# A change to a kernel

A Trainium2 kernel in raw Bass for eight cores. Each change is traced through the code before it is run; then its result is given, and at the end why.

## The inputs

From the reference program:

~~~python
kernel_name = 'mk_prb_d1_jaxref_2048_7d9f79'
def setup_inputs(seed: int = 0):
    np.random.seed(seed)
    _w = jnp.asarray
    def _L0_attn_setup():
        import jax, jax.numpy as jnp
        import numpy as np
        C = 8.0
        B, S, D = (4, 4096, 2048)
        key = jax.random.key(seed)
        k1, k2, k3, k4 = jax.random.split(key, 4)
        x = jax.random.normal(k1, (B, S, D), dtype=jnp.float32)
        std = 1.0 / np.sqrt(D)
        Wa = jax.random.normal(k2, (D, D), dtype=jnp.float32) * std
        Wx = jax.random.normal(k3, (D, D), dtype=jnp.float32) * std
        ba = jnp.zeros((D,), dtype=jnp.float32)
        bx = jnp.zeros((D,), dtype=jnp.float32)
        u = jax.random.uniform(k4, (D,), minval=0.9, maxval=0.999, dtype=jnp.float32)
        Lam = -jnp.log(u ** (-1.0 / C) - 1.0)
        return {'x': x, 'Wa': Wa, 'Wx': Wx, 'ba': ba, 'bx': bx, 'Lam': Lam}
    _L0_attn_in = _L0_attn_setup()
    def _L0_ffn_setup():
        import jax, jax.numpy as jnp
        import numpy as np
        RANK = 64
        SCALING = 1.0 / RANK
        TEMPERATURE = 1.0
        key = jax.random.key(seed)
        k_x, k_a, k_b, k_w = jax.random.split(key, 4)
        B_, S, D = (4, 2048, 2048)
        E, R, O = (8, RANK, 2048)
        x = jax.random.normal(k_x, (B_, S, D), dtype=jnp.float32)
        A = jax.random.normal(k_a, (E, R, D), dtype=jnp.float32) * (1.0 / np.sqrt(D))
        Bw = jax.random.normal(k_b, (E, O, R), dtype=jnp.float32) * 0.02
        Wr = jax.random.normal(k_w, (E, D), dtype=jnp.float32) * (1.0 / np.sqrt(D))
        br = jnp.zeros((E,), dtype=jnp.float32)
        return {'x': x, 'A': A, 'B': Bw, 'Wr': Wr, 'br': br}
    _L0_ffn_in = _L0_ffn_setup()
    _d = {
        "L0_attn_x": _L0_attn_in["x"],
        "L0_attn_Wa": _L0_attn_in["Wa"],
        "L0_attn_Wx": _L0_attn_in["Wx"],
        "L0_attn_ba": _L0_attn_in["ba"],
        "L0_attn_bx": _L0_attn_in["bx"],
        "L0_attn_Lam": _L0_attn_in["Lam"],
        "L0_ffn_A": _L0_ffn_in["A"],
        "L0_ffn_B": _L0_ffn_in["B"],
        "L0_ffn_Wr": _L0_ffn_in["Wr"],
        "L0_ffn_br": _L0_ffn_in["br"],
    }
    _x0 = _d["L0_attn_x"]
    _d["L0_attn_x"] = jax.random.normal(jax.random.fold_in(jax.random.key(seed), 1), (8, 2048, 2048), dtype=_x0.dtype)
    del _x0
    return _d
~~~

## The kernel

This version passes the check below. Parts that the changes do not touch are left out, as marked.

~~~python
import numpy as np
from contextlib import ExitStack
import concourse.bass as bass
import concourse.mybir as mybir
from concourse.bass_utils import run_bass_kernel_spmd
F32 = mybir.dt.float32
BF16 = mybir.dt.bfloat16
F16 = mybir.dt.float16
AF = mybir.ActivationFunctionType
ALU = mybir.AluOpType
AX = mybir.AxisListType.X
S = 2048
D = 2048
EPS = 1e-5
XS = 128.0
class Sem:
# ... lines 17 to 21 left out
    def up(self, *key, by=1):
        self.n += by
        self.at[key] = self.n
        return self.h
    def __getitem__(self, key):
        key = key if isinstance(key, tuple) else (key,)
# ... lines 28 to 32 left out
    def wait_ge(self, *marks):
        for sem, v in marks:
            if self.met.get(id(sem), 0) < v:
                self.met[id(sem)] = v
                self.e.wait_ge(sem.h, v)
# ... lines 38 to 42 left out
SOURCE = {"P1": "A11", "P2": "A12", "P6": "S2", "P5": "S1", "P7": "S3",
          "P3": "S4", "P4": "A22"}
XD, WB, YB0 = 16, 6, 7
# ... lines 46 to 70 left out
ITEMS = items()
NP = len(ITEMS)
AT = {it: q for q, it in enumerate(ITEMS)}
def roles():
    out = {}
    r = {"S1": 4, "A11": 5, "A21": 0, "S2": 1, "A12": 2, "A22": 3}
    for c in range(2):
        out[c, -2] = {"A11": WB, "A12": r["S1"], "A21": r["S2"], "A22": r["A12"]}
        out[c, -1] = {"A11": r["A11"], "A12": r["A21"], "A21": r["A22"], "A22": YB0}
        for u in EU:
            e = out[c, u]
            e["S1"], e["S2"] = e["A22"], e["A11"]
        r = {"A11": r["A11"], "A12": r["S2"], "A21": r["A22"], "A22": r["S1"],
             "S1": r["A21"], "S2": r["A12"]}
        for u in range(UNITS):
            out[c, u] = r
            if u < UNITS - 1:
                r = {"A11": r["S1"], "A12": r["A11"], "A21": r["A21"],
                     "A22": r["S2"], "S1": r["A12"], "S2": r["A22"]}
    for p in out.values():
# ... lines 91 to 96 stand in the diff
    before, after = {}, {}
    def put(where, q, *step):
        where.setdefault(q, []).append(step)
    for c in range(2):
        put(before, AT[c, -1, "P7"], "router", c, 0)
        put(before, AT[c, -1, "P3"], "gates", c, 0)
        put(before, AT[c, -2, "P4"], "router", c, 1)
# ... lines 104 to 120 left out
        for kt in range(8):
# ... lines 122 to 137 left out
def plan():
    steps = []
    add = steps.append
    before, after = extras()
    def item(q):
        add(("combine", q + LA + 1))
        steps.extend(before.get(q, ()))
        add(("product", q))
        add(("prep", q + LA))
# ... lines 147 to 155 stand in the diff
    for u in EU:
# ... lines 157 to 189 stand in the diff
        if kt == 3:
            add(("prep", 3))
            add(("post", 0))
        if kt == 5:
            add(("prep", 4))
            add(("post", 1))
    add(("product", 3))
# ... lines 197 to 224 stand in the diff
    nc = bass.Bass("TRN2", target_bir_lowering=False)
    def din(name, shape, dt=F32):
        return nc.dram_tensor(name, shape, dt, kind="ExternalInput").ap()
    xin = din("x", [S, D])
    xT = din("xT", [D, S])
# ... lines 230 to 243 left out
    def sem(name):
        return Sem(top.enter_context(nc.semaphore(name)), name, marks, known)
    def sb(name, shape, dt=F32):
        return top.enter_context(nc.sbuf_tensor(name, shape, dt))
    ident = sb("identf", [128, 128])
    ones = sb("onesf", [128, 128])
# ... lines 250 to 255 left out
    epsb = sb("epsb", [128, 2])
    wrhl = sb("wrhl", [128, 512], BF16)
    car = sb("car", [128, 16])
    st6 = sb("st6", [128, 24])
    mv = sb("mv", [128, 16])
    sd = sb("sd", [128, 8])
    rs = sb("rs", [128, 8])
# ... lines 263 to 274 left out
    xs = [sb(f"xs{j}", [128, 8192], F16) for j in range(7)]
# ... lines 276 to 281 left out
    bank = [top.enter_context(nc.psum_tensor(f"pb{j}", [128, 512], F32))
            for j in range(8)]
    cst_in = sem("cst_in")
    wr_in = sem("wr_in")
    id_in = sem("id_in")
# ... lines 287 to 292 stand in the diff
    slot_in = [[sem(f"slot_in{j}_{h}") for h in range(2)] for j in range(7)]
    bt_in = [sem(f"bt_in{j}") for j in range(2)]
    hg_in = [sem(f"hg_in{j}") for j in range(NR)]
    hg_out = [sem(f"hg_out{j}") for j in range(2)]
    y_out = [sem(f"y_out{j}") for j in range(4)]
    pe_stat, pe_made, pe_spread, pe_gate, pe_prod, pe_y = (
        sem(n) for n in ("pe_stat", "pe_made", "pe_spread", "pe_gate", "pe_prod", "pe_y"))
    act_x, act_g, act_w, act_r = (sem(n) for n in ("act_x", "act_g", "act_w", "act_r"))
    pool_x, pool_g, pool_w = (sem(n) for n in ("pool_x", "pool_g", "pool_w"))
    dve_s, dve_x, dve_g, dve_w, dve_r = (
        sem(n) for n in ("dve_s", "dve_x", "dve_g", "dve_w", "dve_r"))
    steps = plan()
    def ks(kt):
        return slice(kt * 128, kt * 128 + 128)
# ... lines 307 to 310 left out
    def xc(j, kt, lo=False):
# ... lines 312 to 315 left out
    def source(tb, n):
        return ch[n][:] if tb else x32(1 if n < 8 else 3, n % 8)
    wb = [w[:] for w in wf] + [aux[:], btb[:].bitcast(F32)]
    auxh = [half(aux, o) for o in range(2)]
    T = [half(pa, i) for i in range(5)]
    BMT = T[0]
    DIAG = [[pa[:, 512 + 512 * w + 128 * i:640 + 512 * w + 128 * i] for i in range(4)]
# ... lines 323 to 325 left out
        "p (s w n) -> p s w n", s=2, w=2) for i in range(2)]
    sign16 = T[4].bitcast(BF16)
# ... lines 328 to 333 stand in the diff
    AB, IB, SB = [ch[j] for j in (2, 3, 4, 5)], [ch[j] for j in (6, 6, 7, 8)], ch[9:13]
    HT = {(0, 0): T[0], (1, 0): T[1], (0, 1): T[2], (1, 1): T[3], (2, 1): ch[6][:],
          (3, 1): ch[7][:], (2, 0): ch[8][:], (3, 0): ch[9][:]}
    LG, GX = (ch[10], ch[11]), (ch[12], ch[13])
    SG = [ch[14][:].bitcast(BF16), ch[15][:].bitcast(BF16)]
    def rt(c, hp, blk):
        j = blk if c or hp == 7 else blk % 2
        return (ch[14][:], ch[15][:], T[3], T[4])[j], rt_in[j]
# ... lines 342 to 352 left out
    def tiles(first, step, n=2):
# ... lines 354 to 357 left out
    def split_source(m):
        first, slots = SPLITS[m]
# ... lines 360 to 366 left out
    def g4b(t):
        return bass.AP(t, 0, [[4, 128], [1, 4], [0, 8]])
    def g4s(t, o):
        return bass.AP(t, o, [[32, 128], [8, 4]])
# ... lines 371 to 373 left out
    def split_of(c, j, kt):
        if c:
# ... lines 376 to 383 stand in the diff
                6: (source(1, kt + 8), dve_x["norm", 1, kt + 8]),
                5: (source(1, kt), dve_x["first T1", kt]), 1: (source(1, kt), dve_x["first T2", kt])}[j]
# ... lines 386 to 394 left out
    def weight_source(c, u, name):
        src = SOURCE[name]
# ... lines 397 to 401 left out
    def sync_program(sync):
        q = Eng(sync)
        def load(c, u, name, key=None):
# ... lines 405 to 416 left out
        def prep(i):
# ... lines 418 to 456 left out
        def post(i):
# ... lines 458 to 486 left out
        for step in steps:
            k, a = step[0], step[1:]
            if k == "constants":
                sync.dma_start(ones[:], on_d).then_inc(cst_in.up("ones", by=16), 16)
            elif k == "x load":
# ... lines 492 to 497 stand in the diff
                s, m = a
                hh, kt, slots = s // 8, s % 8, SPLITS[m][1]
                q.wait_ge(act_x["pair", s, m], pool_x["pair", s, m])
                for n, j in enumerate(slots):
                    sync.dma_start(xd[j, :, kt, :, hh * 256:hh * 256 + 256],
                                   PAIR[m % 2][:, n]).then_inc(
                        pair_out[m % 2][n].up(s, m, by=16), 16)
            elif k == "reload":
# ... lines 506 to 508 left out
                if h == 1 and j in (0, 4, 5, 6):
                    q.wait_ge(dve_r["row", 0, j, 7])
                sync.dma_start(xs[j][:, h * 4096:h * 4096 + 4096],
                               xd[j, :, h * 4:h * 4 + 4].rearrange("p k w n -> p (k w n)")
                               ).then_inc(slot_in[j][h].up(j, by=16), 16)
# ... lines 514 to 522 left out
            elif k == "prep":
                prep(*a)
            elif k == "post":
                post(*a)
# ... lines 527 to 529 left out
    def tensor_program(tensor):
        q = Eng(tensor)
        def router(c, tb):
            if c:
                q.wait_ge(dve_r["y", 0, 7, tb])
            else:
                q.wait_ge(*split_of(0, 3, 7), act_x["router"], dve_x["router"])
            parts = [(0 if kt < 8 else 4, kt) for kt in range(16)] if tb == 0 else \
                [(j, kt) for kt in range(16) for j in ((5, 0) if kt < 8 else (6,))]
            for n, (j, kt) in enumerate(parts):
                q.wait_ge(*split_of(c, j, kt % 8))
                for lo in (False, True):
                    g = n % 4
                    mm = tensor.matmul(bank[RB[tb]][32 * g:32 * g + 32, :],
                                       wrhl[:, kt * 32:kt * 32 + 32], xc(j, kt % 8, lo),
                                       start=(n < 4 and not lo), stop=(n >= len(parts) - 4 and lo),
                                       skip_group_check=True, tile_position=(0, 32 * g))
            mm.then_inc(pe_gate.up("router", c, tb), 1)
        def y(i):
# ... lines 549 to 552 left out
            for o in range(2):
# ... lines 554 to 556 left out
                for tb in range(2):
# ... lines 558 to 564 left out
                    for n, (w, m) in enumerate(((bh, mh), (bh, ml), (bl, mh))):
                        mm = tensor.matmul(bank[YB[blk]][:], w, m,
                                           start=(kb == 0 and n == 0), stop=(kb == 3 and n == 2),
                                           skip_group_check=True)
# ... lines 569 to 594 left out
        def product(i):
# ... lines 596 to 610 left out
            for kt in range(8):
                q.wait_ge(*split_of(c, j, kt))
                for n, (w, lo_x) in enumerate(((hi, False), (hi, True), (lo, False))):
                    mm = tensor.matmul(bank[b][:], w[:, ks(kt)], xc(j, kt, lo_x),
                                       start=(start and kt == 0 and n == 0),
                                       stop=(stop and kt == 7 and n == 2),
                                       skip_group_check=True)
            mm.then_inc(pe_prod.up(i), 1)
        made, earlier_made = 0, {}
# ... lines 620 to 637 stand in the diff
                if made < 3:
                    q.wait_ge(dve_x["norm", 1, 15], dve_x["signs"])
                else:
                    q.wait_ge(*earlier_made[made % 3])
                j, plus, minus = MADE[name]
                for src, sign in ((plus, 1), (minus, -1)):
                    q.wait_ge(*split_of(0, src, kt))
                    for lo in (False, True):
                        mm = tensor.matmul(bank[b][:], SIGN[sign], xc(src, kt, lo),
                                           start=(sign == 1 and not lo),
                                           stop=(sign == -1 and lo), skip_group_check=True)
                mm.then_inc(pe_made.up(name, kt), 1)
                earlier_made[made % 3] = split_of(0, j, kt)
                made += 1
            elif k == "spread":
                hh, w = a
                q.wait_ge(dve_x["diagonals", hh], cst_in["ones"])
                if w:
                    q.wait_ge(act_x["spread", hh])
                else:
                    q.wait_ge(dve_x["n", 7] if hh else dve_r["add", 0, -2, "P3"])
                for i in range(4):
                    mm = tensor.matmul(bank[SCB][:, ks(i)], ones[:], DIAG[w][i],
                                       start=True, stop=True, skip_group_check=True)
                mm.then_inc(pe_spread.up(hh, w), 1)
            elif k == "router":
                router(*a)
            elif k == "gates":
# ... lines 666 to 669 left out
                for j in range(4):
                    mm = tensor.matmul(bank[GB[tb]][:, j * 8:j * 8 + 8], LG[tb][:, ks(j)],
                                       selr[:], start=True, stop=True, skip_group_check=True)
                mm.then_inc(pe_gate.up("logits", c, tb), 1)
            elif k == "gated":
# ... lines 675 to 677 left out
                for j in range(4):
                    mm = tensor.matmul(bank[GB[n % 2]][:, ks(j)], GX[n % 2][:, ks(j)], ident[:],
                                       start=True, stop=True, skip_group_check=True)
                mm.then_inc(pe_gate.up("rows", c, n), 1)
            elif k == "product":
                product(*a)
    def scalar_program(scalar):
        q = Eng(scalar)
        def split(j, kt, src):
            scalar.activation(xc(j, kt), src, AF.Copy).then_inc(
                act_x.up("hi", j, kt), 1)
        def sig(c, u, blk, src, bias, ht):
            dst = (IB if u % 2 else AB)[blk]
            scalar.activation(dst[:], src, AF.Sigmoid, bias=bias[:, ht:ht + 1],
                              scale=1.0 / XS).then_inc(act_r.up("sig", c, u, blk), 1)
        def copy(i):
            c, u, name = ITEMS[i]
            q.wait_ge(pe_prod[i])
            if u < 0:
                e = u + 2
                dst = {"P1": T[e], "P6": T[2 + e], "P7": ch[6 + e][:], "P4": ch[8 + e][:]}[name]
                if c and name == "P6" and e:
                    q.wait_ge(dve_r["out", 0, 7, 2])
                elif c and name == "P7":
                    q.wait_ge(dve_r["scan", 0, 7, 1 + e])
                elif c and name == "P4":
                    q.wait_ge(y_out[0][0, 7] if e else dve_r["scan", 0, 7, 3])
                elif name == "P4":
                    q.wait_ge(*split_of(0, 3, 7))
            else:
                dst, v, last = {"P1": (S1B, u - 1, "P7"), "P6": (S2B, u - 1, "P3"),
                                "P7": (S1B, u, "P2")}[name]
                dst = dst[:]
                if v >= 0:
# ... lines 712 to 714 left out
            scalar.activation(dst, bank[u % 2][:], AF.Copy).then_inc(
                act_r.up("copy", c, u, name), 1)
        def post(i):
# ... lines 718 to 723 left out
            bias = bx if isx else ba
            h1, h2 = hp, hp + 8
            if not isx and name == "P2":
                q.wait_ge(dve_r["add", c, u, "P2"], id_in["ident"])
# ... lines 728 to 737 left out
            if isx and name == "P6":
                for blk in range(4):
                    q.wait_ge(act_r["square", c, hp, blk])
                    scalar.activation(SB[blk][:], SB[blk][:], AF.Sqrt, scale=-1.0,
                                      bias=1.0).then_inc(act_r.up("root", c, hp, blk), 1)
# ... lines 743 to 767 left out
            if not isx and name == "P4":
                for blk, ht in ((0, h1), (3, h2), (1, h1), (2, h2)):
                    q.wait_ge(act_r["sig", c, u, blk], act_x["decay"])
                    scalar.activation(AB[blk][:], AB[blk][:], AF.Exp,
                                      scale=cng[:, ht:ht + 1]).then_inc(
# ... lines 773 to 782 left out
        for step in steps:
            k, a = step[0], step[1:]
            if k == "constants":
                scalar.dma_start(T[4][:, 0:128], wr_d).then_inc(wr_in.up("wr", by=16), 16)
                for t, d, name in ((lam, lam_d, 0), (selr, sel_d, 0), (brb, brb_d, 0),
                                   (ba, ba_d, 0), (bx, bx_d, 0), (ident, id_d, "ident")):
                    scalar.dma_start(t[:], d).then_inc(id_in.up(name, by=16), 16)
                q.wait_ge(id_in["ident"])
                scalar.activation(cng[:], lam[:], AF.Exp, scale=-1.0).then_inc(act_x.up("e"), 1)
                q.wait_ge(act_x["e"])
                scalar.activation(lam[:], cng[:], AF.Ln, bias=1.0).then_inc(act_x.up("ln"), 1)
                q.wait_ge(act_x["ln"])
                scalar.activation(cng[:], lam[:], AF.Copy, scale=-8.0).then_inc(
# ... lines 796 to 819 stand in the diff
                j, kt = a
                src, mark = split_tile(j, kt)
                q.wait_ge(mark)
                if j == 1:
                    q.wait_ge(*split_of(0, 0, kt))
                split(j, kt, src)
            elif k == "made":
# ... lines 827 to 829 left out
                if name == "X3":
                    q.wait_ge(*split_of(0, 4, kt))
# ... lines 832 to 838 stand in the diff
                                      AF.Sqrt, bias=epsb[:, 0:1]).then_inc(act_x.up("sd", hh), 1)
            elif k == "spread":
                hh, w = a
                if w == 0:
# ... lines 843 to 845 left out
                    scalar.activation(BMT, bank[SCB][:], AF.Copy).then_inc(
                        act_x.up("spread", hh), 1)
# ... lines 848 to 854 stand in the diff
                    q.wait_ge(pe_made["X3", 7])
                row = 1024 + n // 4 * 128
                scalar.dma_start(T[n % 5], xin[row:row + 128, n % 4 * 512:n % 4 * 512 + 512]
                               ).then_inc(st_in[n % 5].up("later", n, by=16), 16)
            elif k == "land":
# ... lines 860 to 866 left out
                for tb in range(2):
                    col = 1024 + tb * 512 + hh * 256
                    src = xT[:, col:col + 256].rearrange("(h k p) n -> k p h n", h=2, k=8)
                    scalar.dma_start(tiles(2 * tb, 1), src[kt]).then_inc(
# ... lines 871 to 879 left out
            elif k == "router":
                c, tb = a
                q.wait_ge(pe_gate["router", c, tb])
                if c:
                    q.wait_ge(y_out[1 + tb][0, 7])
                else:
                    q.wait_ge(*split_of(0, 3, 7))
                scalar.activation(LG[tb][:], bank[RB[tb]][:], AF.Copy).then_inc(
                    act_g.up("logits", c, tb), 1)
            elif k == "gates":
                q.wait_ge(dve_g["ls", *a])
                scalar.activation(g_ex[:], g_ls[:], AF.Exp).then_inc(act_g.up("exp", *a), 1)
            elif k == "gated":
# ... lines 893 to 896 left out
                if n >= 2:
                    q.wait_ge(hg_out[n % 2][c, n - 2])
                elif c:
                    q.wait_ge(dve_r["out", 0, 7, n])
                else:
                    q.wait_ge(*split_of(0, 3, 7))
                scalar.activation(half(sg, 0), HT[kb, tb], AF.Copy).then_inc(
                    act_g.up("hi", c, n), 1)
                q.wait_ge(act_g["hi", c, n], pool_g["lo", c, n])
                o = hgd[c, kb].rearrange("p (w t n) -> p w t n", w=2, t=2)[:, :, tb, :]
                scalar.dma_start(o, sg.rearrange("p (w n) -> p w n", w=2)).then_inc(
                    hg_out[n % 2].up(c, n, by=16), 16)
            elif k == "prep":
                i = a[0]
                if i >= NP:
# ... lines 912 to 915 left out
                if name[0] == "H":
                    kb = int(name[1])
                    q.wait_ge(*[hg_out[m % 2][c, m] for m in range(8) if GATED[m][1] == kb])
# ... lines 919 to 924 stand in the diff
            elif k == "post":
                post(*a)
    def vector_program(vector):
        q = Eng(vector)
        def add(i):
            c, u, name = ITEMS[i]
            if u < 0:
                e = u + 2
                t = {"P2": T[e], "P7": ch[6 + e][:], "P3": T[2 + e]}[name]
                q.wait_ge(pe_prod[AT[c, u, "P5"] if name == "P7" else i],
                          act_r["copy", c, u, {"P2": "P1", "P7": "P7", "P3": "P6"}[name]])
                vector.tensor_tensor(t, t, bank[2 + e][:], ALU.add).then_inc(
                    dve_r.up("add", c, u, name), 1)
                return
            isx = u % 2
            s, b, blk = {"P2": (S1B, C_, 0), "P7": (S1B, C_, 3), "P3": (S2B, C_, 1)}[name]
            dst = (IB if isx else AB)[blk]
            hp = u // 2
            q.wait_ge(pe_prod[AT[c, u, "P5"] if name == "P7" else i],
                      act_r["copy", c, u, {"P2": "P1", "P7": "P7", "P3": "P6"}[name]])
            if isx and hp == 0:
                q.wait_ge(*gating_done(c))
            if isx and name == "P3":
                q.wait_ge(dve_r["scan", c, hp, 0])
            elif hp > 0 or c:
                q.wait_ge(dve_r["scan", *before(c, hp), 1 if isx and name == "P2" else blk])
            vector.tensor_tensor(dst[:], s[:], bank[b][:], ALU.add).then_inc(
                dve_r.up("add", c, u, name), 1)
# ... lines 953 to 975 left out
        def scan(c, hp, blk):
            row, tb = blk // 2, blk % 2
# ... lines 978 to 1008 left out
        def post(i):
# ... lines 1010 to 1047 left out
            vector.tensor_tensor(wb[r["S1"]], wb[r["A21"]], wb[r["A22"]], ALU.add).then_inc(
                dve_w.up("S1", c, u), 1)
# ... lines 1050 to 1052 left out
            vector.tensor_tensor(wb[r["S3"]], wb[r["A11"]], wb[r["A21"]], ALU.subtract).then_inc(
                dve_w.up("S3", c, u), 1)
        def combine(i):
# ... lines 1056 to 1060 left out
            if name == "P6":
# ... lines 1062 to 1076 left out
                q.wait_ge(dve_w["S1", c, u], wb_in[r["A11"]]["A11", c, u])
# ... lines 1078 to 1085 left out
        def build(s, kk):
            if kk == 0:
                hh = s // 8
                q.wait_ge(land_in[0]["land", s], land_in[1]["land", s], act_x["spread", hh])
# ... lines 1090 to 1092 left out
                vector.tensor_tensor(all_tiles, all_tiles, all_scales, ALU.mult).then_inc(
                    dve_x.up("n", s), 1)
            elif kk == 2:
                q.wait_ge(dve_x["n", s], act_x["pair", s, 0], pool_x["pair", s, 0])
                vector.tensor_tensor(tiles(0, 2), tiles(2, 1), tiles(0, 2), ALU.subtract
                                     ).then_inc(dve_x.up("T1 T3", s), 1)
                q.wait_ge(dve_x["T1 T3", s], act_x["pair", s, 1], pool_x["pair", s, 1])
                vector.tensor_tensor(LT[3], LT[3], LT[0], ALU.subtract).then_inc(
                    dve_x.up("T2", s), 1)
# ... lines 1102 to 1115 stand in the diff
            if k == "constants":
                vector.memset(epsb[:, 0:1], EPS).then_inc(dve_x.up("eps0"), 1)
                vector.memset(epsb[:, 1:2], EPS / XS ** 2).then_inc(dve_x.up("eps"), 1)
                vector.memset(wrhl[:], 0.0).then_inc(dve_x.up("router zero"), 1)
                q.wait_ge(id_in["ident"])
                vector.tensor_copy(SIGN[1], ident[:]).then_inc(dve_x.up("sign"), 1)
                vector.tensor_scalar(SIGN[-1], ident[:], -1.0, None, ALU.mult).then_inc(
                    dve_x.up("signs"), 1)
                q.wait_ge(wr_in["wr"], act_x["router"])
                vector.tensor_tensor(wr_view(8), wr_src, wr_view(0), ALU.subtract).then_inc(
# ... lines 1126 to 1144 stand in the diff
            elif k == "split" and a[0] == 6 and a[1] % 2:
                kt = a[1]
                q.wait_ge(act_x["hi", 6, kt])
                vector.tensor_tensor(xc(6, kt, True), source(1, kt + 8), xc(6, kt), ALU.subtract
                                     ).then_inc(dve_x.up("lo", 6, kt), 1)
            elif k == "T1":
                kt = a[0]
                q.wait_ge(dve_x["norm", 1, kt], dve_x["norm", 0, kt])
                vector.tensor_tensor(source(1, kt), source(1, kt), source(0, kt), ALU.subtract
                                     ).then_inc(dve_x.up("first T1", kt), 1)
            elif k == "T2":
                kt = a[0]
                q.wait_ge(dve_x["norm", 1, kt + 8], *split_of(0, 5, kt))
                vector.tensor_tensor(source(1, kt), source(1, kt + 8), source(1, kt), ALU.subtract
                                     ).then_inc(dve_x.up("first T2", kt), 1)
            elif k == "made":
                name, kt = a
                j = MADE[name][0]
                q.wait_ge(pe_made[name, kt], act_x["hi", j, kt])
                if name == "X3":
                    q.wait_ge(*split_of(0, 4, kt))
                vector.tensor_tensor(xc(j, kt, True), bank[TMPB[made % 3]][:], xc(j, kt),
                                     ALU.subtract).then_inc(dve_x.up("lo", j, kt), 1)
                made += 1
# ... lines 1169 to 1175 stand in the diff
                    q.wait_ge(*[done["pair", 7, m] for m in (2, 3) for done in (act_x, pool_x)])
                else:
                    q.wait_ge(act_x["sd", 1])
                    vector.reciprocal(rs[:], sd[:]).then_inc(dve_x.up("rs"), 1)
                for i in range(4):
                    o = 4 * hh + 8 * (i // 2) + 2 * (i % 2)
                    vector.tensor_scalar(DIAG[0][i], ident[:], mv[:, o:o + 1], float(D),
                                         ALU.mult, ALU.mult).then_inc(
                        dve_x.up("mean diagonal", hh, i), 1)
                q.wait_ge(dve_x["rs"])
                for i in range(4):
                    vector.tensor_scalar(DIAG[1][i], ident[:], rs[:, 4 * hh + i:4 * hh + i + 1],
                                         XS * D, ALU.mult, ALU.mult).then_inc(
# ... lines 1189 to 1193 left out
            elif k == "rows":
                c, n = a
                tb, kb = GATED[n]
                gv = bass.AP(g_g[tb], 2 * kb, [[32, 128], [8, 4], [1, 2], [0, 64]])
                q.wait_ge(dve_g["gates", c, tb])
                if n > 1:
                    q.wait_ge(pe_gate["rows", c, n - 2])
                elif c:
                    q.wait_ge(dve_r["sx", 0, 7, 3], y_out[3][0, 7])
                else:
                    q.wait_ge(*split_of(0, 3, 7))
                vector.tensor_copy(GX[n % 2].rearrange("p (j e r) -> p j e r", j=4, e=2), gv
                                   ).then_inc(dve_g.up("rows", c, n), 1)
            elif k == "gated":
                c, n = a
                tb, kb = GATED[n]
                u, name = ((-2, "P2"), (-1, "P2"), (-2, "P3"), (-1, "P3"), (-2, "P4"), (-1, "P4"),
                           (-2, "P7"), (-1, "P7"))[n]
                q.wait_ge(act_r["copy", c, u, "P4"] if name == "P4" else dve_r["add", c, u, name])
# ... lines 1213 to 1220 stand in the diff
            elif k == "post":
                post(*a)
    def gates(vector, q, c, tb):
        gb = GB[tb]
        q.wait_ge(pe_gate["logits", c, tb], id_in["ident"])
        vector.scalar_tensor_tensor(g_lt[:], bank[gb][:, 0:32], 1.0 / XS, brb[:], ALU.mult,
# ... lines 1227 to 1235 left out
        vector.reciprocal(g_rc[:], g_sm[:]).then_inc(dve_g.up("rc", c, tb), 1)
        q.wait_ge(dve_g["rc", c, tb])
        vector.tensor_tensor(g4(g_pr), g4(g_ex), g4b(g_rc), ALU.mult).then_inc(
# ... lines 1239 to 1254 left out
        vector.tensor_tensor(g_c1[:], g_c1[:], g_c2[:], ALU.mult).then_inc(
            dve_g.up("c", c, tb), 1)
        q.wait_ge(dve_g["c", c, tb])
        vector.scalar_tensor_tensor(g_g[tb][:], g_pr[:], 1.0 / (64.0 * XS), g_c1[:], ALU.mult,
                                    ALU.mult).then_inc(dve_g.up("gates", c, tb), 1)
    def pool_program(pool):
        q = Eng(pool)
        def less(dst, src, hi, mark, *key_of):
# ... lines 1263 to 1274 stand in the diff
                    continue
                q.wait_ge(act_x["hi", j, kt])
                if j == 1:
                    q.wait_ge(*split_of(0, 0, kt))
                less(xc(j, kt, True), split_tile(j, kt)[0], xc(j, kt), pool_x, "lo", j, kt)
            elif k == "build":
                s, kk = a
                for m in {1: (0, 1), 3: (2, 3)}.get(kk, ()):
                    q.wait_ge(act_x["pair", s, m])
# ... lines 1284 to 1312 left out
    with nc.Block("all") as blk:
        @blk.sync
        def _(sync):
            sync_program(sync)
        @blk.tensor
        def _(tensor):
            tensor_program(tensor)
        @blk.scalar
        def _(scalar):
            scalar_program(scalar)
        @blk.vector
        def _(vector):
            vector_program(vector)
        @blk.gpsimd
        def _(gpsimd):
# ... lines 1328 to 1379 left out
~~~

## The check

Each version is built for the chip and then run in the instruction-level simulator with its race detector on. The run must end, and the outputs must be finite and agree with the reference within bounds. A version can fail by a data race, a semaphore race, a deadlock, NaN or inf, wrong values, a read of memory that it has not written, or a refusal by the build. The simulator fills memory that was never written with NaN and refuses most reads of bytes that still belong to an earlier tile. The race detector takes semaphore waits and drains, with what follows from them, as order. Queue order serves between TensorE's matmuls and transposes, except in the row-tile case below; on another engine it does not order a compute instruction's write after an earlier compute instruction's read, whatever the distance. It also counts as data races, when nothing orders them, two engines on one PSUM bank and 32-partition quadrant, reads included; two matmuls from different row tiles of one tiling mode into one bank and quadrant; and two Pool instructions in which different Q7 cores both read or both write the same 16 partitions, the cores being counted from each operand's start partition. A wait on an engine's compute instruction covers its earlier compute instructions. Most reads of SBUF or PSUM bytes last written under another tensor's name are refused, padding included.

## Change 1, to the kernel above

~~~diff
--- before.py
+++ after.py
@@ -91,6 +91,7 @@
         p["S3"], p["S4"] = p["A21"], p["A12"]
     return out
 ROLE = roles()
+EARLY = (0, 1, 2, 3, 8, 9, 10, 11)
 GATED = [(0, 0), (0, 1), (1, 0), (1, 1), (0, 2), (0, 3), (1, 2), (1, 3)]
 SPLITS = ((0, (0, 4)), (3, (6,)), (0, (5, 3)), (2, (2, 1)))
 def extras():
@@ -147,9 +148,13 @@
         steps.extend(after.get(q, ()))
         add(("post", q))
     add(("constants",))
-    for tb in range(2):
-        for n in range(XD):
-            add(("x load", tb, n))
+    for n in range(XD):
+        add(("x load", 0, n))
+    for i in range(4):
+        for h in range(2):
+            add(("row load", i, h))
+    for n in range(XD):
+        add(("x load", 1, n))
     for name in ("A11", "A12"):
         for u in EU:
             add(("load", 0, u, name))
@@ -157,33 +162,32 @@
         for name in ("A21", "A22"):
             add(("load", 0, u, name))
     for n in range(XD):
-        add(("mean", 0, n))
+        add(("mean", n))
     add(("mean out", 0))
     for n in range(XD):
         add(("centre", 0, n))
-    add(("scale", 0))
-    for n in range(XD):
-        add(("mean", 1, n))
+        add(("first stats", n))
+    add(("first means",))
+    for n in EARLY:
+        add(("centre", 1, n))
+    add(("scale",))
+    add(("first scales",))
     for kt in range(8):
         add(("norm", 0, kt))
         add(("split", 0, kt))
-        if kt == 3:
-            add(("mean out", 1))
-    add(("prep", 0))
-    for n in range(XD):
-        add(("centre", 1, n))
-    add(("product", 0))
-    add(("prep", 1))
-    add(("product", 1))
+    for q in range(2):
+        add(("prep", q))
+        add(("product", q))
     for kt in range(8):
         add(("norm", 0, kt + 8))
         add(("split", 4, kt))
     for u in EU:
-        add(("first sums", u))
-    add(("scale", 1))
+        add(("first S1", u))
     add(("prep", 2))
     add(("product", 2))
     for kt in range(8):
+        if kt not in EARLY:
+            add(("centre", 1, kt))
         add(("norm", 1, kt))
         add(("T1", kt))
         add(("split", 5, kt))
@@ -197,28 +201,36 @@
     add(("post", 2))
     add(("product", 4))
     for kt in range(8):
+        if kt + 8 not in EARLY:
+            add(("centre", 1, kt + 8))
         add(("norm", 1, kt + 8))
         add(("T2", kt))
         add(("split", 1, kt))
         if kt == 2:
             add(("prep", 5))
             add(("post", 3))
-        if kt == 4:
-            add(("combine", 6))
-            add(("prep", 6))
     add(("product", 5))
     add(("post", 4))
-    add(("combine", 7))
+    add(("first S3", -2))
+    add(("combine", 6))
+    add(("prep", 6))
     for kt in range(8):
         add(("made", "T3", kt))
+        if kt == 3:
+            add(("first S3", -1))
+            add(("combine", 7))
+            add(("prep", 7))
+    add(("product", 6))
+    add(("post", 5))
+    for kt in range(8):
         add(("made", "X3", kt))
         add(("split", 6, kt))
         if kt == 1:
-            add(("prep", 7))
-        if kt == 4:
             add(("prep", 8))
-    add(("post", 5))
-    for q in range(6, NP):
+    add(("combine", 10))
+    add(("prep", 9))
+    add(("post", 6))
+    for q in range(7, NP):
         item(q)
     return steps
 def program(marks, known):
@@ -287,6 +299,7 @@
     wb_in = [sem(f"wb_in{j}") for j in range(8)]
     x_in = [[sem(f"x_in{tb}_{n}") for n in range(16)] for tb in range(2)]
     rt_in = [sem(f"rt_in{j}") for j in range(4)]
+    row_in = [sem(f"row_in{i}_{h}") for i in range(4) for h in range(2)]
     st_in = [sem(f"st_in{j}") for j in range(5)]
     land_in = [sem(f"land_in{j}") for j in range(2)]
     pair_out = [[sem(f"pair_out{j}_{n}") for n in range(2)] for j in range(2)]
@@ -328,6 +341,9 @@
     SIGN = {1: sign16[:, 256:384], -1: sign16[:, 384:512]}
     MB, VB, TMPB = (4, 6), (5, 7), (4, 6, 5)
     MEAN = [half(ring[3][:].bitcast(F32), tb) for tb in range(2)]
+    ROWS = [xs[j][:].bitcast(F32)[:, 2048 * i:2048 * i + 2048] for j in (2, 6) for i in range(2)]
+    FIRST = [[xs[5][:].bitcast(F32)[:, 512 * w + 128 * i:512 * w + 128 * i + 128]
+              for i in range(4)] for w in range(2)]
     RB, GB = (4, 5), (6, 7)
     C_, SCB, YB = 3, 2, (4, 5, 6, 7)
     S1B, S2B, XSB = ch[0], ch[1], ch[13]
@@ -376,8 +392,10 @@
             return (slot_in[j][kt // 4][j],)
         by_dve = j in (2, 3) or (j == 6 and kt % 2)
         return act_x["hi", j, kt], (dve_x if by_dve else pool_x)["lo", j, kt]
+    def by_pool(tb, n):
+        return n in EARLY[4:] if tb else n % 3 == 2
     def centred(tb, n):
-        return (pool_x if n % 3 == 2 else dve_x)["centred", tb, n]
+        return (pool_x if by_pool(tb, n) else dve_x)["centred", tb, n]
     def split_tile(j, kt):
         return {0: (source(0, kt), dve_x["norm", 0, kt]),
                 4: (source(0, kt + 8), dve_x["norm", 0, kt + 8]),
@@ -492,6 +510,11 @@
                 tb, n = a
                 sync.dma_start(source(tb, n), xT[ks(n), tcols(0, tb)]).then_inc(
                     x_in[tb][n].up("x", by=16), 16)
+            elif k == "row load":
+                i, h = a
+                sync.dma_start(ROWS[i][:, 1024 * h:1024 * h + 1024],
+                               xin[512 + 128 * i:640 + 128 * i, 1024 * h:1024 * h + 1024]
+                               ).then_inc(row_in[2 * i + h].up("row", by=16), 16)
             elif k == "load":
                 load(*a)
             elif k == "keep":
@@ -620,18 +643,25 @@
         for step in steps:
             k, a = step[0], step[1:]
             if k == "mean":
-                tb, n = a
-                q.wait_ge(cst_in["ones"], x_in[tb][n]["x"])
-                mm = tensor.matmul(bank[MB[tb]][:], ones[:], source(tb, n), start=(n == 0),
+                n = a[0]
+                q.wait_ge(cst_in["ones"], x_in[0][n]["x"])
+                mm = tensor.matmul(bank[MB[0]][:], ones[:], source(0, n), start=(n == 0),
                                    stop=(n == XD - 1), skip_group_check=True)
                 if n == XD - 1:
-                    mm.then_inc(pe_stat.up("mean", tb), 1)
-            elif k == "centre":
-                tb, n = a
-                q.wait_ge(act_x["square", tb, n])
-                tensor.matmul(bank[VB[tb]][:], ones[:], T[n % 4], start=(n == 0),
+                    mm.then_inc(pe_stat.up("mean", 0), 1)
+            elif k == "centre" and a[0] == 0:
+                n = a[1]
+                q.wait_ge(act_x["square", n])
+                tensor.matmul(bank[VB[0]][:], ones[:], T[n % 4], start=(n == 0),
                               stop=(n == XD - 1), skip_group_check=True).then_inc(
-                    pe_stat.up("square", tb, n), 1)
+                    pe_stat.up("square", n), 1)
+            elif k in ("first means", "first scales"):
+                w = int(k == "first scales")
+                q.wait_ge(dve_x["first diagonals", w])
+                for i in range(4):
+                    mm = tensor.matmul(bank[(MB[1], VB[1])[w]][:, ks(i)], ones[:], FIRST[w][i],
+                                       start=True, stop=True, skip_group_check=True)
+                mm.then_inc(pe_stat.up("first spread", w), 1)
             elif k == "made":
                 name, kt = a
                 b = TMPB[made % 3]
@@ -796,24 +826,25 @@
                     act_x.up("decay"), 1)
                 q.wait_ge(wr_in["wr"], dve_x["router zero"])
                 scalar.activation(wr_view(0), wr_src, AF.Copy).then_inc(act_x.up("router"), 1)
-            elif k == "centre":
-                tb, n = a
-                q.wait_ge(centred(tb, n))
+            elif k == "centre" and a[0] == 0:
+                n = a[1]
+                q.wait_ge(centred(0, n))
                 if n >= 4:
-                    q.wait_ge(pe_stat["square", tb, n - 4])
-                elif tb:
-                    q.wait_ge(pe_stat["square", 0, 12 + n])
-                scalar.activation(T[n % 4], source(tb, n), AF.Square).then_inc(
-                    act_x.up("square", tb, n), 1)
+                    q.wait_ge(pe_stat["square", n - 4])
+                scalar.activation(T[n % 4], source(0, n), AF.Square).then_inc(
+                    act_x.up("square", n), 1)
             elif k == "scale":
-                tb = a[0]
-                q.wait_ge(pe_stat["square", tb, XD - 1], dve_x["eps"])
-                scalar.activation(bank[VB[tb]][:], bank[VB[tb]][:], AF.Sqrt,
+                q.wait_ge(pe_stat["square", XD - 1], dve_x["eps"])
+                scalar.activation(bank[VB[0]][:], bank[VB[0]][:], AF.Sqrt,
                                   bias=epsb[:, 1:2], scale=1.0 / XS ** 2).then_inc(
-                    act_x.up("root", tb), 1)
-            elif k == "mean out":
-                tb = a[0]
-                q.wait_ge(pe_stat["mean", tb])
+                    act_x.up("root"), 1)
+            elif k == "first scales":
+                q.wait_ge(dve_s["first aggr", 3])
+                scalar.activation(sd[:, 0:4], bass.AP(mv, 1, [[16, 128], [2, 4]]), AF.Sqrt,
+                                  bias=epsb[:, 0:1]).then_inc(act_x.up("first sd"), 1)
+            elif k in ("mean out", "first means"):
+                tb = int(k == "first means")
+                q.wait_ge(pe_stat["first spread", 0] if tb else pe_stat["mean", 0])
                 scalar.activation(MEAN[tb], bank[MB[tb]][:], AF.Copy).then_inc(
                     act_x.up("mean", tb), 1)
             elif k == "split":
@@ -832,7 +863,7 @@
                 split(j, kt, bank[TMPB[made % 3]][:])
                 made += 1
             elif k == "roots":
-                q.wait_ge(dve_s["aggr", 7])
+                q.wait_ge(dve_s["later aggr", 7])
                 for hh in range(2):
                     var = bass.AP(mv, 4 * hh + 1, [[16, 128], [8, 2], [2, 2]])
                     scalar.activation(bass.AP(sd, 4 * hh, [[8, 128], [2, 2], [1, 2]]), var,
@@ -848,7 +879,7 @@
             elif k == "later load":
                 n = a[0]
                 if n >= 5:
-                    q.wait_ge(dve_s["later", n - 5])
+                    q.wait_ge(dve_s["later", (n - 5) // 4, (n - 5) % 4])
                 elif n < 4:
                     q.wait_ge(act_g["hi", 0, n], pool_g["lo", 0, n])
                 else:
@@ -919,6 +950,8 @@
                     scalar.dma_start(ring[i % NR][:], hgd[c, kb]).then_inc(
                         hg_in[i % NR].up(i, by=16), 16)
                     continue
+                if i == 3:
+                    q.wait_ge(centred(1, EARLY[-1]))
                 q.wait_ge(*weight_source(c, u, name))
                 scalar.activation(hilo(i)[0], wb[ROLE[c, u][SOURCE[name]]], AF.Copy).then_inc(
                     act_w.up("hi", i), 1)
@@ -1102,14 +1135,15 @@
                 q.wait_ge(dve_x["T2", s])
                 vector.tensor_tensor(LT[1], LT[1], LT[3], ALU.subtract).then_inc(
                     dve_x.up("X3", s), 1)
-        def stats(tile, piece, src, *key):
-            if piece == 0 and tile:
-                q.wait_ge(dve_s["aggr", tile - 1])
-            vector.bn_stats(st6[:, 6 * piece:6 * piece + 6], src).then_inc(dve_s.up(*key), 1)
+        def stats(tile, piece, src, when, earlier):
+            if piece == 0 and earlier:
+                q.wait_ge(dve_s[earlier])
+            vector.bn_stats(st6[:, 6 * piece:6 * piece + 6], src).then_inc(
+                dve_s.up(when, tile, piece), 1)
             if piece == 3:
-                q.wait_ge(dve_s[key])
+                q.wait_ge(dve_s[when, tile, piece])
                 vector.bn_aggr(mv[:, 2 * tile:2 * tile + 2], st6[:]).then_inc(
-                    dve_s.up("aggr", tile), 1)
+                    dve_s.up(when + " aggr", tile), 1)
         made = 0
         for step in steps:
             k, a = step[0], step[1:]
@@ -1126,19 +1160,43 @@
                     dve_x.up("router"), 1)
             elif k == "centre":
                 tb, n = a
-                if n % 3 != 2:
-                    q.wait_ge(act_x["mean", tb])
+                if not by_pool(tb, n):
                     v = source(tb, n)
+                    if tb:
+                        q.wait_ge(pe_stat["first spread", 0], x_in[1][n]["x"])
+                    else:
+                        q.wait_ge(act_x["mean", 0])
                     vector.tensor_tensor(v, v, bank[MB[tb]][:], ALU.subtract).then_inc(
                         dve_x.up("centred", tb, n), 1)
             elif k == "scale":
-                tb = a[0]
-                q.wait_ge(act_x["root", tb])
-                vector.reciprocal(bank[VB[tb]][:], bank[VB[tb]][:]).then_inc(
-                    dve_x.up("scale", tb), 1)
+                q.wait_ge(act_x["root"])
+                vector.reciprocal(bank[VB[0]][:], bank[VB[0]][:]).then_inc(dve_x.up("scale"), 1)
+            elif k == "first stats":
+                n = a[0]
+                i, piece = n // 4, n % 4
+                q.wait_ge(row_in[2 * i + piece // 2]["row"])
+                stats(i, piece, ROWS[i][:, 512 * piece:512 * piece + 512], "first",
+                      ("first aggr", i - 1) if i else None)
+            elif k == "first means":
+                q.wait_ge(dve_s["first aggr", 3], id_in["ident"])
+                for i in range(4):
+                    vector.tensor_scalar(FIRST[0][i], ident[:], mv[:, 2 * i:2 * i + 1], float(D),
+                                         ALU.mult, ALU.mult).then_inc(
+                        dve_x.up("first diagonals", 0), 1)
+            elif k == "first scales":
+                q.wait_ge(act_x["first sd"])
+                vector.reciprocal(rs[:, 0:4], sd[:, 0:4]).then_inc(dve_x.up("first rs"), 1)
+                q.wait_ge(dve_x["first rs"])
+                for i in range(4):
+                    vector.tensor_scalar(FIRST[1][i], ident[:], rs[:, i:i + 1], XS * D,
+                                         ALU.mult, ALU.mult).then_inc(
+                        dve_x.up("first diagonals", 1), 1)
             elif k == "norm":
                 tb, n = a
-                q.wait_ge(dve_x["scale", tb], act_x["square", tb, n])
+                if tb:
+                    q.wait_ge(pe_stat["first spread", 1], centred(1, n))
+                else:
+                    q.wait_ge(dve_x["scale"], act_x["square", n])
                 v = source(tb, n)
                 vector.tensor_tensor(v, v, bank[VB[tb]][:], ALU.mult).then_inc(
                     dve_x.up("norm", tb, n), 1)
@@ -1169,7 +1227,8 @@
             elif k == "later sum":
                 n = a[0]
                 q.wait_ge(st_in[n % 5]["later", n])
-                stats(n // 4, n % 4, T[n % 5], "later", n)
+                stats(n // 4, n % 4, T[n % 5], "later",
+                      ("later aggr", n // 4 - 1) if n > 3 else ("first aggr", 3))
             elif k == "diagonals":
                 hh = a[0]
                 if hh:
@@ -1213,8 +1272,9 @@
                 q.wait_ge(pe_gate["rows", c, n])
                 vector.tensor_tensor(HT[kb, tb], HT[kb, tb], bank[GB[n % 2]][:], ALU.mult
                                      ).then_inc(dve_g.up("gated", c, n), 1)
-            elif k == "first sums":
+            elif k == "first S1":
                 sum1(0, *a)
+            elif k == "first S3":
                 sum3(0, *a)
             elif k == "combine":
                 combine(*a)
@@ -1263,12 +1323,15 @@
             pool.tensor_tensor(dst, src, hi, ALU.subtract).then_inc(mark.up(*key_of), 1)
         for step in steps:
             k, a = step[0], step[1:]
-            if k == "mean out":
-                tb = a[0]
+            if k in ("mean out", "first means"):
+                tb = int(k == "first means")
                 q.wait_ge(act_x["mean", tb])
-                for n in range(2, XD, 3):
-                    v = source(tb, n)
-                    less(v, v, MEAN[tb], pool_x, "centred", tb, n)
+                for n in range(XD):
+                    if by_pool(tb, n):
+                        v = source(tb, n)
+                        if tb:
+                            q.wait_ge(x_in[1][n]["x"])
+                        less(v, v, MEAN[tb], pool_x, "centred", tb, n)
             elif k == "split":
                 j, kt = a
                 if j == 6 and kt % 2:
~~~

### Trace

1. Hunks in order, without judgement.
- `EARLY` added: tiles 0–3 and 8–11 of the second token half.
- `plan`: eight row loads between the two sets of x loads; `mean` only for half 0; new steps `first stats`, `first means`, `first scales`; late `centre` steps; `first S1`/`first S3` split; preps, posts and combines moved.
- `row_in`: eight semaphores.
- `ROWS` in xs[2] and xs[6]; `FIRST` in xs[5].
- `by_pool`/`centred`: who centres a tile.
- Sync: row loads. PE: ones-matmuls from `FIRST` into banks `MB[1]`=6 and `VB[1]`=7.
- ACT: squares only for half 0, `first scales` root into `sd[:, 0:4]`, MEAN[1] copied at `first means`, a wait at prep 3, renamed marks.
- DVE: `stats` keys, `centre`, `scale`, `first stats`, diagonals, `norm`, `later sum`.
- Pool: MEAN subtraction by `by_pool`.

2. Row loads. `xs` tiles are 8192 F16, so 4096 F32; `2048 * i` with i = 0, 1 gives two rows per slot, four `ROWS` over xs[2] and xs[6]. Trip i=0, h=0 writes columns 0–1023 with `row_in[0]`; the last, i=3, h=1, writes columns 1024–2047 of `ROWS[3]` with `row_in[7]`. DVE reads with `row_in[2 * i + piece // 2]`: piece 0 and 1 use half 0, 2 and 3 half 1. Each semaphore gets one DMA of 16, so a full count means landed data, as the Trainium skill's DMA page requires. DRAM rows 512 to 1023 are the second 512 tokens, matching half 1. Source and index agree.

3. Are `ROWS` overwritten too early? xs[6] is first written by `split(6, kt)` on ACT, whose mark is `dve_x["norm", 1, kt + 8]`. That DVE instruction follows all `first stats` on the same queue, and a wait covers earlier ones. xs[2] is written by `made "X3"` after `pe_made`, and PE waited `dve_x["norm", 1, 15]`. Both close.

4. Statistics. Tile 0 piece 0 has `earlier` None; tile 1 piece 0 waits `first aggr 0` before reusing st6; tile 3 ends at `mv[:, 6:8]`. `bn_aggr` waits its own piece 3. In `later sum`, n=0..3 gives ("first aggr", 3), n=4 gives ("later aggr", 0). The later overwrite of mv columns 0–7 comes after ACT's `first sd` read, since DVE waited `act_x["first sd"]`, and after the diagonal reads, since `norm` waited on PE's spread, which waited on the diagonals. Ordered.

5. `FIRST`: w=0 uses F32 columns 0–511, w=1 columns 512–1023 of xs[5]. DVE writes four diagonals and PE waits `dve_x["first diagonals", w]`, whose repeated key holds the last count. The result is mean in bank 6 and XS/std in bank 7: diag × D, with `ones` evidently carrying 1/D as the existing `spread` does. xs[5] is next written by `split(5, kt)` after `first T1`, after `norm(1, kt)`, after `pe_stat["first spread", 1]`. PE is finished with `FIRST` by then.

6. Deadlock question over the opening. PE: 16 means, 16 squares, first means, first scales. ACT: mean out 0, 16 squares, first means, scale, first scales. DVE: centre for half 0 with `first stats` (half 1's rows) in between, diagonals, centre 0–3 of half 1, reciprocal, then the second diagonals. DVE diagonals need only row data and ident; PE spread 0 needs them; ACT root needs PE square 15; `first sd` needs `first aggr 3`. No cycle appears in these lines.

7. Bank 6 after PE's spread 0: who reads it? ACT:
`q.wait_ge(pe_stat["first spread", 0] if tb else pe_stat["mean", 0])`
`scalar.activation(MEAN[tb], bank[MB[tb]][:], AF.Copy)`
With tb=1 this reads bank 6 across 128 partitions and 512 columns.
DVE, at `centre` (1, 0):
`q.wait_ge(pe_stat["first spread", 0], x_in[1][n]["x"])`
`vector.tensor_tensor(v, v, bank[MB[tb]][:], ALU.subtract)`
which also reads bank 6 over all partitions. `by_pool(1, n)` is true only for 8–11, so n=0, 1, 2, 3 all go to DVE here. Does anything order ACT's copy against these four?

8. Testing that. The removed line was `q.wait_ge(act_x["mean", tb])`; now it remains only in the else branch, for tb=0. DVE's waits on `act_x` before `centre` (1, 0) are `act_x["router"]` and `act_x["mean", 0]`. The `up` calls count in ACT queue order: router, mean 0, sixteen squares, then mean 1. So neither earlier wait reaches mean 1. The next DVE wait on ACT is `act_x["root"]` in `scale`, which is after `centre` (1, 0..3) and (8..11) in the plan. In the other direction, ACT's `first means` waits only on `pe_stat`; its earlier waits on `centred(0, n)` precede these DVE instructions. Its wait cannot cover them. The `x_in` wait orders only a DMA.

9. So both engines are released by the same PE increment and may read bank 6 together. The Trainium skill's PSUM page says ScalarE-read with VectorE-read on one bank and quadrant collides, reads included, and gives wrong data. The check counts that as a data race. In half 0 the DVE read is after `act_x["mean", 0]`, so only half 1 is exposed. This holds on every schedule, because no path of waits joins the pair.

10. Remaining places. MEAN[1] in ring[3]: Pool waits `act_x["mean", 1]`; prep 3 waits `centred(1, 11)`, Pool's last read, so that reuse closes if prep 3 is the first user; the ring length is left out. Bank 7: PE writes it, DVE `norm(1, n)` reads it after spread 1, and no ACT access remains there. Bank 5: ACT's root, then DVE's reciprocal, ordered by `act_x["root"]`. Bank 6 reused by `made` waits `dve_x["norm", 1, 15]`, after DVE's last centring.

11. Late centring. Tiles 4–7 and 12–15 run on DVE just before their norm, with `centred(1, n)` awaited on `dve_x`; Pool tiles 8–11 are awaited through `pool_x`. Both writers of `source(1, n)` are covered before the multiply.

12. Ranking. One fault is met: the unordered ACT and DVE reads of bank 6 at the second half's mean, occurring before any product is formed. No build refusal or cycle shows in the printed lines before it. The forecast is a data race of the PSUM-bank kind, certain on the waits as printed.

Verdict before the run: it fails with a data race (chance of passing: 4 in 100).

### Result

The version failed with a data race.

~~~text
PsumBankConflict: PSUM bank conflict (core 0): DVE READ(pb6) and the earlier Activation READ(pb6) both use PSUM bank 6, partitions 0-31, and nothing orders them: the earlier instruction is Activation instruction #29 and engine DVE is only synchronized with Activation instructions through #28.
Prior Instruction I-9198 : ACT Activation out=[dt.float32@ring3_set+512:[[1024, 128], [1, 512]]] in=[dt.float32@pb6_set:[[512, 128], [1, 512]], 0, 1, 0] func=ActivationFunctionType.Copy  update:S[act_x]++1
Current Instruction I-11556 : DVE TensorTensor out=[dt.float32@ch0_set:[[512, 128], [1, 512]]] in=[dt.float32@ch0_set:[[512, 128], [1, 512]], dt.float32@pb6_set:[[512, 128], [1, 512]]] op=AluOpType.subtract  update:S[dve_x]++1
~~~

## Trying a fix

Steps 7 to 9 of the trace found this fault. Activation instruction #29 is the copy into MEAN[1] in ring3, and the DVE subtraction writes ch0, which is centre (1, 0), covered only through #28. The repair must make DVE's centring of half 1 wait for act_x["mean", 1].

~~~diff
--- before.py
+++ after.py
@@ -1164,5 +1164,5 @@
                     v = source(tb, n)
                     if tb:
-                        q.wait_ge(pe_stat["first spread", 0], x_in[1][n]["x"])
+                        q.wait_ge(act_x["mean", 1], x_in[1][n]["x"])
                     else:
                         q.wait_ge(act_x["mean", 0])
~~~

The copy itself waits for PE's spread, so the new mark orders DVE after both, and x_in still covers the loaded tile. No cycle is added: ACT reaches the copy before the root, needing only half 0's centring and squares, the spread and earlier work. Banks 5 and 7 show no like pair. The main remaining risk is a fault hidden in the moved preps, posts and combines, whose bodies are mostly left out. Chance of passing: 79 in 100.

The patched version failed with a data race.

~~~text
RaceCondition: Single-core race (core 0)
WRITE(ch10) without proper synchronization with prior op READ(ch10) which is Pool instruction #56, but this WRITE is only synchronized with Pool instructions through #55.
Prior Instruction I-14165 :  PL TensorTensor out=[dt.float16@xs6_set+2560:[[8192, 128], [1, 512]]] in=[dt.float32@ch10_set:[[512, 128], [1, 512]], dt.float16@xs6_set+2048:[[8192, 128], [1, 512]]] op=AluOpType.subtract  update:S[pool_x]++1
Current Instruction I-9378 : ACT Activation out=[dt.float32@ch10_set:[[512, 128], [1, 512]]] in=[dt.float32@pb4_set:[[512, 128], [1, 512]], 0, 1, 0] func=ActivationFunctionType.Copy  update:S[act_g]++1
~~~

### A second try, on top of the first

The bank 6 fault is gone and one it hid now shows. Pool #56 writes the low half of xs6 at kt=2, reading ch10 = source(1, 10). ACT's write from bank 4 into ch10 = LG[0] is step ("router", 0, 0), reaching only Pool #55. Its guard split_of(0, 3, 7) names ACT and DVE marks, not Pool's slot 6 work, and router half 0 reads slots 0 and 4. The old plan prepared item 8 at kt=4 of the split loop, so product 8's wait likely covered Pool's kt=2 subtraction. Change 1's `if kt == 1:` before `add(("prep", 8))` puts that preparation, likely #55, earlier. ACT must wait for slot 6 itself. Waiting for kt=6 and kt=7 also covers ch11 to ch15, reused by later gating steps, and keeps the new plan.

~~~diff
--- before.py
+++ after.py
@@ -915,5 +915,5 @@
                     q.wait_ge(y_out[1 + tb][0, 7])
                 else:
-                    q.wait_ge(*split_of(0, 3, 7))
+                    q.wait_ge(*split_of(0, 3, 7), *split_of(0, 6, 6), *split_of(0, 6, 7))
                 scalar.activation(LG[tb][:], bank[RB[tb]][:], AF.Copy).then_inc(
                     act_g.up("logits", c, tb), 1)
~~~

ACT now follows Pool's last slot 6 subtraction and DVE's, so every reader of ch8 to ch15 in that loop is finished before LG[0] is written. All awaited steps precede the router in every engine's plan and need nothing from it, so no cycle arises. The logits chain carries the order to the GX and SG reuses. Left-out waits in posts, combines and landing loads may still have relied on the old interleaving; that is the main risk. Chance of passing: 77 in 100.

The patched version passed the check.

The patched version passed and was not run on a chip. Both waits are real orders and keep the change's plan; no run tested the second alone. For ch10 the kt=2 mark would do; waiting for kt=6 and kt=7 orders more than that write needs, and guards later gating writes too. That preparing item 8 early exposed the read rests on left-out lines.

## Why change 1 failed

The rule for the first fault is in the Trainium skill's PSUM page: two engines on one bank and 32-partition quadrant collide, read against read included. Before the change `q.wait_ge(act_x["mean", tb])` protected both halves. On a chip the page gives `PSUM_COLLISION`, status 1004 and mostly wrong data for colliding readers, so harm is possible whenever the two overlap; not run here.

The rule for the second is that a buffer may be rewritten only after its last reader on another engine, and that a wait on an engine covers only the instructions up to the one awaited. The ACT router step waits on PE and on slot 3, and neither reaches Pool's slot 6 work of kt=2. Nothing named that reader before the change either: the order probably came from a weight preparation queued behind it on Pool, which the new plan queues ahead of it.

The trace in hindsight. The forecast was right, by the real cause. Steps 7 to 9 decided it: `act_x["mean", 0]` and `act_x["router"]` do not reach mean 1. Step 12's "certain on the waits as printed" holds for the missing order; step 9's "may read bank 6 together" is the right strength for actual overlap.

Step 12's "One fault is met" did not hold for the whole change: the first repair uncovered a race on ch10. Step 1 lists the moved preps, posts and combines, but no later step asks which reuse had leaned on their old places. Step 10's "Remaining places" covers MEAN[1] and the banks and leaves out `LG`, `GX` and `SG`, which reuse ch10 to ch15 behind waits on `split_of(0, 3, 7)`.

Step 3 names the wrong writer of xs[2]. `made "X3"` waits `split_of(0, 4, kt)`, the readers of `source(0, kt + 8)`, which `x32(1 if n < 8 else 3, n % 8)` puts in slot 3; so X3 is written to xs[3] and `made "T3"` writes xs[2]. The step's conclusion stands, because T3 comes first and PE's first three `made` steps wait `dve_x["norm", 1, 15]`. Step 10's ring reuse rested on left-out lines, and step 5 guessed that `ones` carries 1/D. The patched version's pass is consistent with both, in the simulator only.

To carry over. When a change replaces a wait on one reader of a PSUM bank with a wait on the bank's writer, check that the two readers on different engines are still ordered, since read against read collides per bank and quadrant. When it also moves steps within a queue, list each buffer reuse whose order came only from where those steps stood, and check that some chain of waits still reaches its last reader.
